# A change to a kernel

A Trainium2 kernel in raw Bass. Each change is traced through the code before it is run; then its result is given, and at the end why.

## The inputs

From the reference program:

~~~python
kernel_name = 'mk_flamingo_gated_d2_seqx_r8_3856e9'
~~~

The reference program's inputs, by name, type and shape:

~~~text
x: float32 [4, 256, 256]
ctx_512: float32 [4, 256, 64]
mask_SxS2_bk1: bool [256, 256]
mask_BxS2_bf0: bool [4, 256]
g_xattn: float32 [2]
g_ffn: float32 [2]
L0_xattn_Wq: float32 [64, 64]
L0_xattn_bq: float32 [64]
L0_xattn_Wk: float32 [64, 64]
L0_xattn_bk: float32 [64]
L0_ffn_router_w: float32 [8, 256]
L0_ffn_shared_gate: float32 [176, 256]
L0_ffn_shared_up: float32 [176, 256]
L0_ffn_shared_down: float32 [256, 176]
L0_ffn_w_gate: float32 [8, 176, 256]
L0_ffn_w_up: float32 [8, 176, 256]
L0_ffn_w_down: float32 [8, 256, 176]
L1_xattn_Wq: float32 [2048, 256]
L1_xattn_w_kc_q: float32 [16, 128, 192]
L1_xattn_w_kc_kv: float32 [16, 128, 64]
L1_xattn_W_qr: float32 [16, 192, 64]
L1_xattn_W_kr: float32 [16, 64, 64]
L1_xattn_Wo: float32 [256, 2048]
L1_ffn_Wr: float32 [256, 8]
L1_ffn_Wg: float32 [8, 256, 256]
L1_ffn_Wu: float32 [8, 256, 256]
L1_ffn_Wd: float32 [8, 256, 256]
~~~

## The kernel

This version passes the check below. Parts that the changes do not touch are left out, as marked.

~~~python
from contextlib import ExitStack
import numpy as np
import concourse.bass as bass
from concourse import mybir
ALU = mybir.AluOpType
ACT = mybir.ActivationFunctionType
F32 = mybir.dt.float32
F32R = mybir.dt.float32r
BF16 = mybir.dt.bfloat16
U8 = mybir.dt.uint8
U32 = mybir.dt.uint32
I32 = mybir.dt.int32
AX = mybir.AxisListType
P = 128
B, S, H = 4, 256, 256
T = S // P
HC = H // P
DC = 64
NE = 8
I0 = 176
NH = 16
NP = NH // 2
# ... lines 23 to 31 left out
SORTED = NE + MORE
# ... lines 33 to 35 left out
IP = 192
GU0 = 2 * HC * IP
WE0 = GU0 + 2 * H
J0 = NE + NE // 2
def take(stage, n=1):
    while n != 0:
        if next(stage, "over") == "over":
            assert n is None
            return
        n = n and n - 1
def spread(a, n, b, m):
    for _, s in sorted([((i + 0.5) / n, 0) for i in range(n)] + [((i + 0.5) / m, 1) for i in range(m)]):
        take((a, b)[s])
def run_all(attn0, fold, keys, share, dense0, plan0, tiles0, queries, body, output, ffn1_head, weights, plan, tiles):
    scores, fo, ks, d0, t0, w = attn0(), fold(), keys(), dense0(), tiles0(), weights()
# ... lines 51 to 54 left out
    take(fo)
# ... lines 56 to 59 left out
    take(fo)
# ... lines 61 to 63 left out
    take(fo)
# ... lines 65 to 67 left out
    take(fo)
    take(sh[0])
    take(d0)
    take(sh[0])
    for b in range(1, B):
        take(sh[b])
        take(d0)
        take(fo)
        take(sh[b])
        take(d0)
        take(sh[b])
        take(fo)
        take(d0)
        take(sh[b])
        take(d0)
# ... lines 83 to 104 stand in the diff
    spread(q[1], 8, o[0], 4)
    take(q[1], None)
    take(t0, None)
    take(o[0], None)
    for b in (1, 2):
        take(v[b])
        if b > 1:
            spread(v[b], 2, o[b - 1], 3)
            take(v[b])
            take(o[b - 1], None)
            spread(v[b], 3, q[b + 1], 2)
        else:
            spread(v[b], 6, q[b + 1], 2)
        take(heads[b - 1])
        spread(v[b], 5, q[b + 1], 5)
        take(heads[b - 1])
        spread(v[b], 4, q[b + 1], 5)
        take(heads[b - 1], None)
        spread(v[b], 3, q[b + 1], 3)
# ... lines 124 to 127 left out
    spread(v[3], 2, o[2], 3)
# ... lines 129 to 134 left out
    take(v[3], 2)
    take(heads[2], None)
    take(v[3])
    take(plan(), None)
# ... lines 139 to 156 stand in the diff
    ctx = ExitStack()
    with ctx:
        def sb(name, shape, dt=F32):
            return ctx.enter_context(nc.sbuf_tensor(name, shape, dt))
# ... lines 161 to 173 left out
        SG = 2 * I0 + NE
        wr1 = sb("wr1", [P, HC, NE])
        with nc.sbuf_tensor("early_go", [P, 2 * NP * H], F32) as early:
            early_go = early[:, :]
        Go = sb("Go", [P, 2, NP, H], F32R)
# ... lines 179 to 195 left out
        fT = sb("fT", [P, HC, S])
        fTb = sb("fTb", [P, HC, S], BF16)
# ... lines 198 to 255 left out
        w_qrb = folding("w_qrb", [P, NP, R])
        w_kr = folding("w_kr", [P, NP, DC])
# ... lines 258 to 263 left out
        NXIN = 4
        xin = sb("xin", [P, NXIN, H])
        xT = sb("xT", [P, 2, 2, HC * P], F32R)
# ... lines 267 to 270 left out
        ctxs = passing("ctxs", [P, 2, NP, S], F32R)
        f2s = passing("f2s", [P, 2, HC * S], F32R)
        Qs_odd = passing("Qs_odd", [P, 2, NP, S], F32R)
        Mq = passing("Mq", [P, 2, HC, NH * DC], F32R)
        with nc.sbuf_tensor("over32", [P, 2 * NP * S], F32) as over_q:
            over32 = over_q[:, :]
        Qs = [passing("Qs_even", [P, 2, NP, S], F32R), Qs_odd]
        ex = over32[:, 0:1024].rearrange("p (n t s) -> p n t s", n=2, t=T)
        egh = over32[:, 1024:4096].bitcast(BF16)
        eg, he = (egh[:, n * J0 * S:(n + 1) * J0 * S].rearrange("p (j s) -> p j s", j=J0) for n in range(2))
        mask_add = over32[:, 1024:3072].rearrange("p (n t s) -> p n t s", n=B, t=T)
        w_sgu = passing("w_sgu", [P, HC, SG])
# ... lines 283 to 285 left out
        th = passing("th", [P, T, I0])
        hs = passing("hs", [P, T, I0])
# ... lines 288 to 292 left out
        gu_all = passing("gu_all", [P, J0 * 2 * S], BF16)
        gu = gu_all[:, :].rearrange("p (j a s) -> p j a s", j=J0, a=2)
# ... lines 295 to 302 left out
        xT0 = gu_all[:, 2048:2560].rearrange("p (n c s) -> p n c s", n=2, c=HC)
        gu0 = gu_all[:, 2560:3328].rearrange("p (n a i) -> p n a i", n=2, a=2)
        eg0 = gu_all[:, 3328:3712].rearrange("p (n i) -> p n i", n=2)
        he0 = gu_all[:, 3712:4224].rearrange("p (n i) -> p n i", n=2)
# ... lines 307 to 309 left out
        f3s = sb("f3s", [P, 2, HC * S], F32R)
# ... lines 311 to 321 left out
        def w1_matrix(e, m, part):
# ... lines 323 to 325 left out
            return W1[:, at:at + 1024].rearrange("p (c a i) -> p c a i", c=HC, a=2)[:, :, m]
# ... lines 327 to 329 left out
        def flat(ap):
            return ap.rearrange("p a b -> p (a b)")
# ... lines 332 to 335 left out
        ld_xin = [sem(f"ld_xin_{n}") for n in range(NXIN)]
# ... lines 337 to 342 left out
        S_ = {}
        for n in ("pool_step mask_f mask_sum rstd_ready zero_set dve_step "
                  "rope_step kT_ready k_hi k_split stats_done f0_ready f2_ready f3_ready qk_sb qk_ready s0_ready "
                  "s0_masked max0 exp0 x1_ready x2_ready x3_ready w1_hi w1_lo "
                  "fT0_ready fT2_ready fT3_ready fT0_sb f2_hi f2_lo fT3_sb fTb_ready su_ready gu_ready gu_sb eg_exp eg_ready e1 he_ready "
# ... lines 348 to 354 stand in the diff
            S_[n] = sem(n)
        cnt = {}
        def done(ins, name, k=1):
            cnt[name] = cnt.get(name, 0) + k
            ins.then_inc(S_[name], k)
        def own(eng, name):
            eng.wait_ge(S_[name], cnt[name])
# ... lines 362 to 370 left out
        def wait_fill0(pe, i):
            if i - 2 >= J0:
                pe.wait_ge(S_["de_sb"], i - 2 - J0 + 1)
# ... lines 374 to 379 left out
        def wait_fill1(pe, b, i):
# ... lines 381 to 383 left out
            elif b == 1 and i < 2:
                pe.wait_ge(S_["y0_sb"], SORTED)
# ... lines 386 to 404 left out
        def bank_t(kind, i):
            return bank[TILE_BANKS[FILL_AT[kind, i] % 3]]
        def wait_fill_t(pe, kind, i):
            n = FILL_AT[kind, i] - 3
            if n >= 0:
                k, j = FILLS_T[n]
                if k == "x":
                    pe.wait_ge(S_["xT0_sb"], j + 1)
                elif k == "g":
                    pe.wait_ge(S_["gu0_sb"], j + 1)
                elif k == "h":
                    pe.wait_ge(S_["hT0_sb"], j + 1)
                else:
                    pe.wait_ge(S_["y0_sb"], j + 1)
            return bank_t(kind, i)
# ... lines 420 to 427 left out
        def fold_out():
            return bank[5][:, H:2 * H].rearrange("p (c k) -> p c k", c=HC)
# ... lines 430 to 441 left out
        def w1_free(eng, e):
            if e < 3:
                eng.wait_ge(S_["d0_ready"], SORTED)
                eng.wait_ge(S_["acc0_ready"], 2 * T * NS)
# ... lines 446 to 462 left out
        def _(sp):
# ... lines 464 to 473 left out
            load(sp, w_sgu[:, :, 0:I0], d["sgT"].rearrange("(c p) n -> p c n", p=P), "shared")
            load(sp, w_sgu[:, :, I0:2 * I0], d["suT"].rearrange("(c p) n -> p c n", p=P), "shared")
            load(sp, w_sgu[:, :, 2 * I0:SG], d["rwT"].rearrange("(c p) n -> p c n", p=P), "shared")
            load(sp, w_sd[:, 0, :], d["sdT"][0:P, :], "shared")
            load(sp, w_sd[0:I0 - P, 1, :], d["sdT"][P:I0, :], "shared")
# ... lines 479 to 500 left out
            def load_x0(i):
                if i == 0:
                    sp.wait_ge(S_["e_fold"], NP)
                    sp.wait_ge(scattered, PLACED)
                if i >= NXIN:
                    sp.wait_ge(S_["xT0_ready"], i - NXIN + 1)
                sp.dma_start(xin[:, i % NXIN], xs0[i * P:(i + 1) * P, :]).then_inc(ld_xin[i % NXIN], 16)
            def store_y0(i):
                sp.wait_ge(S_["y0_sb"], i + 1)
                sp.dma_start(ys0[i * P:(i + 1) * P, :], y0[:, i % 2]).then_inc(y_out[i % 2], 16)
            for i in range(NXIN):
                load_x0(i)
            for s in range(SORTED + 3):
                if s >= 3:
                    store_y0(s - 3)
                if s + NXIN < SORTED:
                    load_x0(s + NXIN)
            def load_w1(k):
                e, m = divmod(k, 3)
                if k >= NWIN:
                    sp.wait_ge(S_["w1_lo"], k - NWIN + 1)
                sp.dma_start(w_in[:, k % NWIN].rearrange("p (c i) -> p c i", c=IC),
                             d[("L1_ffn_Wg", "L1_ffn_Wu", "L1_ffn_Wd")[m]][e].rearrange("(c p) i -> p c i", p=P)).then_inc(ld_w1[k % NWIN], 16)
            def load_x(i):
                n = SORTED + i
                if i == 0:
                    sp.wait_ge(scattered, 2 * PLACED)
                if i >= NXIN:
                    sp.wait_ge(S_["xT_ready"], i - NXIN + 1)
                sp.dma_start(xin[:, n % NXIN], xs[i * P:(i + 1) * P, :]).then_inc(ld_xin[n % NXIN], 16)
            def store_y(i):
                n = SORTED + i
                sp.wait_ge(S_["y_sb"], i + 1)
                sp.dma_start(ys[i * P:(i + 1) * P, :], y[:, n % 2]).then_inc(y_out[n % 2], 16)
            for k in range(13):
# ... lines 536 to 545 stand in the diff
                if s + 6 < SORTED:
                    load_x(s + 6)
            ov = out.rearrange("b (t p) h -> p b t h", p=P)
            for t in range(T):
# ... lines 550 to 554 left out
        def _(pool):
# ... lines 556 to 562 left out
            done(pool.tensor_scalar(mask_sf[:], mask_s, MASKED, None, ALU.mult), "mask_f")
            done(pool.tensor_scalar(mask_kf, mask_k, MASKED, None, ALU.mult), "mask_f")
# ... lines 565 to 581 left out
            def w1_split(e):
                w1_free(pool, e)
                for m in range(3):
                    k = 3 * e + m
                    pool.wait_ge(S_["w1_hi"], k + 1)
                    w1_loaded(pool, k)
                    done(pool.tensor_tensor(w1_matrix(e, m, 1), w_in[:, k % NWIN].rearrange("p (c i) -> p c i", c=IC),
                                            w1_matrix(e, m, 0).bitcast(F32), ALU.subtract), "w1_lo")
            def scatter0(b):
                if b == 1:
                    pool.wait_ge(S_["slots0_ready"], 1)
                    pool.wait_ge(zeroed, 32)
                for t in range(T):
# ... lines 595 to 600 stand in the diff
                        pool.wait_ge(y_out[par], 16 * ((SORTED + 1 - par) // 2))
                for t in range(T):
                    for k in range(2):
                        n = ((b - 1) * T + t) * 2 + k
                        if n >= NGA:
                            pool.wait_ge(S_["acc0_ready"], n - NGA + 1)
# ... lines 607 to 633 left out
            def rotate():
# ... lines 635 to 640 left out
                done(pool.tensor_tensor(rv[:, :, :, 0:h2], cv[:, :, :, h2:DC], tab(sin, 0, h2), ALU.mult), "rope_step")
                done(pool.tensor_tensor(rv[:, :, :, h2:DC], cv[:, :, :, 0:h2], tab(sin, h2, h2), ALU.mult), "rope_step")
                done(pool.tensor_tensor(kvv[:, :, :, 0:DC], cv, tab(cos, 0, DC), ALU.mult), "rope_step")
# ... lines 644 to 646 left out
            rstd_of(0)
            rotate()
            load(pool, W0e[:, :, GU0:WE0], d["w0"][:, :, GU0:WE0], "w0_d")
            load(pool, perm_c[:], d["perm_c"], "w0_d")
# ... lines 651 to 659 stand in the diff
            gather0(3)
            rstd_of(2)
            rstd_of(3)
            rstd_of(0)
            w1_split(0)
            rstd_of(1)
            for e in range(1, 3):
# ... lines 667 to 675 stand in the diff
        def _(act):
            def attn0():
                loaded(act, "mask")
                done(act.activation(tgate[:], gates[:], ACT.Tanh), "act_const")
                loaded(act, "ident")
                done(act.activation(ident_b[:], ident[:], ACT.Copy), "act_const")
                done(act.activation(ident_r[:], ident[:], ACT.Copy), "act_const")
                for n in range(2):
                    done(act.activation(negmT[:, n].rearrange("p (h k) -> p h k", h=2), ident[:, 0:2, None].to_broadcast([P, 2, P]), ACT.Copy),
# ... lines 685 to 694 left out
            def share(b):
# ... lines 696 to 700 left out
                done(act.activation(flat(fT[:]), bank[0][:], ACT.Copy), "fT0_sb")
                yield
                for t in range(T):
# ... lines 704 to 706 left out
                    done(act.activation(th[:, t], bank[(3, 0)[t]][:, 0:I0], ACT.Tanh, scale=0.5), "th_ready")
# ... lines 708 to 716 left out
                done(act.activation(hsT[:, 0], bank[0][:, 0:S], ACT.Copy, scale=0.5), "hsT_sb")
                done(act.activation(hsT[0:I0 - P, 1], bank[0][0:I0 - P, S:2 * S], ACT.Copy, scale=0.5), "hsT_sb")
                yield
                yield
            def dense0():
# ... lines 722 to 725 left out
                for j in range(J0):
                    act.wait_ge(S_["gu_ready"], j + 1)
                    done(act.activation(flat(gu[:, j]), bank0(j)[:], ACT.Copy), "gu_sb")
# ... lines 729 to 731 left out
                    done(act.activation(eg[:, j], eg[:, j], ACT.Copy, bias=1.0), "eg_ready")
                    yield
                yield
                for n in range(8):
# ... lines 736 to 738 left out
                    done(act.activation(flat(de[:, n % 2]), bank0(J0 + n)[:], ACT.Copy), "de_sb")
# ... lines 740 to 743 left out
            def keys():
                yield
                for n in range(2):
                    act.wait_ge(S_["kT_ready"], n + 1)
                    for lo in (0, DC):
                        done(act.activation(Kh[lo:lo + DC, n * 512:(n + 1) * 512], bank_k(n)[0:DC, :], ACT.Copy), "k_hi")
                    yield
            def fold():
                for s in range(NP + 3):
                    if s < NP:
# ... lines 754 to 756 left out
                        act.activation(ea_s[s % 2], bank[4][:], ACT.Copy)
                        done(act.activation(eb_s[s % 2], bank[5][:, 0:H], ACT.Copy), "eb_sb")
                    if 1 <= s < NP + 1:
# ... lines 760 to 762 left out
                        done(act.activation(f_s[:, (s - 1) % 2], bank[6][:, 0:H], ACT.Copy), "f_sb")
                    if 2 <= s < NP + 2:
# ... lines 765 to 767 left out
                        done(act.activation(mt_s[:, (s - 2) % 2], bank[7][:, 0:H], ACT.Copy), "mt_sb")
                    if s >= 3:
                        act.wait_ge(S_["m_fold"], s - 2)
                        done(act.activation(m_of(0, s - 3), fold_out(), ACT.Copy), "m_hi")
                    yield
                for n in range(4):
                    act.wait_ge(S_["g_fold"], n + 1)
                    if n == 0:
                        act.wait_ge(S_["max0"], B)
                        act.wait_ge(S_["rope_step"], 5)
                    done(act.activation(flat(Go[:, 0, 2 * n:2 * n + 2]), bank_go(n)[:], ACT.Copy), "g_hi")
                    yield
# ... lines 780 to 793 stand in the diff
                        act.wait_ge(S_["gu0_ready"], s + 1)
                        if s >= 2:
                            act.wait_ge(S_["he0_ready"], s - 1)
                        done(act.activation(gu0[:, s % 2], bank_t("g", s)[:, 0:2 * IP].rearrange("p (a i) -> p a i", a=2), ACT.Copy), "gu0_sb")
                        own(act, "gu0_sb")
                        done(act.activation(eg0[:, s % 2, 0:I0], gu0[:, s % 2, 0, 0:I0], ACT.Exp, scale=-1.0), "eg0_exp")
                        own(act, "eg0_exp")
                        done(act.activation(eg0[:, s % 2, 0:I0], eg0[:, s % 2, 0:I0], ACT.Copy, bias=1.0), "eg0_ready")
                    if 2 <= s < SORTED + 2:
                        i = s - 2
                        act.wait_ge(S_["d0_ready"], i + 1)
# ... lines 805 to 812 stand in the diff
                        if i >= 2:
                            act.wait_ge(S_["d0_ready"], i - 1)
                        done(act.activation(flat(heT0[:, i % 2]), bank_t("h", i)[:, 0:2 * P], ACT.Copy), "hT0_sb")
                    yield
                for _ in range(NS):
                    yield
            def queries(b):
# ... lines 820 to 823 left out
                done(act.activation(f2s[:, 0], bank1(b, 0)[:], ACT.Copy), "f2_hi")
                yield
                for n in range(4):
# ... lines 827 to 829 left out
                    for par in range(2):
                        half = slice(DC * par, DC * par + DC)
                        done(act.activation(flat(Qs[b % 2][half, par, 2 * n:2 * n + 2]), bank1(b, FILL_Q + n)[half, :], ACT.Copy), "q_hi")
                    yield
                for _ in range(NP):
# ... lines 835 to 838 left out
                done(act.activation(negmT[0:NH, b % 2], bank1(b, FILL_MT)[0:NH, 0:S], ACT.Copy), "mT_sb")
                yield
            def body(b):
                if b == 0:
                    act.wait_ge(S_["f_fold"], NP)
                for h in range(NH + 4):
                    if h < NH:
# ... lines 846 to 849 left out
                        done(act.activation(flat(pT[:, n % 3]), bank_st(n)[:], ACT.Exp), "p_ready")
                    if h >= 7 and (h - 7) % 4 == 0:
# ... lines 852 to 855 left out
                        done(act.activation(flat(ctxs[:, 0, 2 * k:2 * k + 2]), bank[0][:], ACT.Copy), "cT_hi")
# ... lines 857 to 861 left out
            def ffn1_head(b):
# ... lines 863 to 868 left out
                done(act.activation(flat(fT[:]), bank_head(b)[:], ACT.Copy), "fT3_sb")
                if b == NS:
                    act.wait_ge(S_["o_ready"], B)
                    done(act.activation(f3s[:, 0], bank_head(b)[:], ACT.Copy), "f3_hi")
# ... lines 873 to 876 left out
            def weights():
                for e in range(NE):
                    w1_free(act, e)
                    for m in range(3):
                        k = 3 * e + m
                        w1_loaded(act, k)
                        done(act.activation(w1_matrix(e, m, 0), w_in[:, k % NWIN].rearrange("p (c i) -> p c i", c=IC), ACT.Copy), "w1_hi")
# ... lines 884 to 886 left out
            def tiles():
                def lead_x(i):
# ... lines 889 to 891 left out
                    done(act.activation(xT[:, i % 2, 0], bank_x(i)[:, 0:HC * P], ACT.Copy), "xT_hi")
# ... lines 893 to 895 left out
                for s in range(TILES + 3):
# ... lines 897 to 903 left out
                    if 2 <= s < SORTED + 2:
# ... lines 905 to 907 left out
                        done(act.activation(y[:, n % 2], bank_d(i)[:, 0:H], ACT.Copy), "y_sb")
                    if s + 2 < SORTED:
                        lead_x(s + 2)
                    if 1 <= s < TILES + 1:
# ... lines 912 to 915 left out
                        done(act.activation(hTs[:, i % 2, 0], bank_h(i), ACT.Copy), "hT1_hi")
# ... lines 917 to 920 left out
        def _(pe):
            def transpose_f(bk, rows_f, ready):
                for c in range(HC):
# ... lines 924 to 953 left out
            def share(b):
# ... lines 955 to 967 left out
                for t in range(T):
                    for c in range(HC):
# ... lines 970 to 977 left out
                for t in range(T):
                    ins = pe.transpose(bank[0][0:I0 - P, S + t * P:S + (t + 1) * P], hs[:, t, P:I0], ident[:])
# ... lines 980 to 982 left out
                for t in range(T):
                    o = bank[3][:, t * H:(t + 1) * H]
                    pe.matmul(o, hsT[:, 0, t * P:(t + 1) * P], w_sd[:, 0], start=True, stop=False)
                    ins = pe.matmul(o, hsT[0:I0 - P, 1, t * P:(t + 1) * P], w_sd[0:I0 - P, 1], start=False, stop=True)
                done(ins, "sd_ready")
                yield
            def dense0():
                pe.wait_ge(S_["fTb_ready"], 1)
                loaded(pe, "w0_gu")
                for j in range(J0):
# ... lines 993 to 999 left out
                    else:
                        parts = [(slice(DC * k, DC * k + DC), 2 * (j - NE) + k, P, IP) for k in range(2)]
                    for a in range(2):
                        for rows_at, e, lo, hi in parts:
                            for c in range(HC):
                                at = (2 * c + a) * IP
# ... lines 1006 to 1020 left out
                pe.wait_ge(S_["he_ready"], J0)
                for n in range(8):
                    t, q = n // 4, n % 4
                    bk = wait_fill0(pe, J0 + n)
# ... lines 1025 to 1033 left out
                    weigh(n)
                    yield
                yield
            def keys():
                yield
                pe.wait_ge(S_["rope_step"], 5)
                pe.wait_ge(S_["eb_sb"], NP)
                pe.wait_ge(S_["m_lo"], NP)
                for n in range(2):
                    for k in range(4):
                        ins = pe.transpose(bank_k(n)[0:DC, k * P:(k + 1) * P], kv[:, 4 * n + k, 0:DC], ident[:])
                    done(ins, "kT_ready")
                    yield
            def fold():
                def both(first):
                    return ((first + par, slice(DC * par, DC * par + DC)) for par in range(2))
                def of_q(p):
# ... lines 1051 to 1054 left out
                    if p >= 4:
                        pe.wait_ge(S_["m_lo"], p - 3)
# ... lines 1057 to 1080 left out
                def turn(p):
                    pe.wait_ge(S_["mt_sb"], p + 1)
                    pe.wait_ge(S_["eb_sb"], min(p + 4, NP))
                    if p >= NP - 3:
                        pe.wait_ge(S_["m_lo"], p)
                    for c in range(HC):
                        ins = pe.transpose(bank[5][:, H + c * P:H + (c + 1) * P], mt_s[:, p % 2, c * P:(c + 1) * P], ident[:])
                    done(ins, "m_fold")
                for s in range(NP + 3):
                    if s < NP:
                        of_q(s)
                    if 1 <= s < NP + 1:
                        of_r(s - 1)
                    if 2 <= s < NP + 2:
# ... lines 1095 to 1098 left out
                loaded(pe, "kkv_wo")
                for n in range(4):
                    if n == 0:
                        pe.wait_ge(S_["f_sb"], NP)
                    elif n == 1:
                        pe.wait_ge(S_["mt_sb"], NP)
                    elif n == 2:
                        pe.wait_ge(S_["k_split"], 4)
                    elif n == 3:
                        pe.wait_ge(S_["g_lo"], 1)
                    for j in range(2):
                        for par in range(2):
                            h = 2 * (2 * n + j) + par
                            ins = pe.matmul(bank_go(n)[par * DC:(par + 1) * DC, j * H:(j + 1) * H], w_kv[:, h], w_o[:, h],
# ... lines 1113 to 1131 left out
            def tiles0():
# ... lines 1133 to 1137 left out
                def turn_x(i):
                    pe.wait_ge(ld_xin[i % NXIN], 16 * (i // NXIN + 1))
                    bk = wait_fill_t(pe, "x", i)
                    for c in range(HC):
                        ins = pe.transpose(bk[:, c * P:(c + 1) * P], xin[:, i % NXIN, c * P:(c + 1) * P], ident[:])
                    done(ins, "xT0_ready")
                def gate_up(i):
                    pe.wait_ge(S_["xT0_sb"], i + 1)
                    bk = wait_fill_t(pe, "g", i)
                    for c in range(HC):
                        ins = pe.matmul(bk[:, 0:2 * IP], xT0[:, i % 2, c], weights_of(i, c * 2 * IP, 2 * IP), start=(c == 0), stop=(c == 1))
                    done(ins, "gu0_ready")
                def turn_h(i):
                    pe.wait_ge(S_["he0_ready"], i + 1)
                    bk = wait_fill_t(pe, "h", i)
                    pe.matmul(bk[:, 0:P], he0[:, i % 2, 0:P], ident_b[:], start=True, stop=True)
                    for lo in (0, DC):
                        ins = pe.matmul(bk[lo:lo + DC, P:2 * P], he0[:, i % 2, P:IP], ident_b[:], start=True, stop=True)
                    done(ins, "hT0_ready")
                def down(i):
                    pe.wait_ge(S_["hT0_sb"], i + 1)
                    bk = wait_fill_t(pe, "d", i)
                    for c in range(2):
# ... lines 1161 to 1166 stand in the diff
                turn_x(1)
                yield
                for s in range(SORTED + 3):
                    if s < SORTED:
                        gate_up(s)
# ... lines 1172 to 1180 left out
            def output(b):
                pe.wait_ge(S_["cT_lo"], 4 * (b + 1))
                pe.wait_ge(S_["ctx_ready"], NP * (b + 1))
                pe.wait_ge(S_["g_lo"], 4)
                if b:
                    pe.wait_ge(S_["router_sb"], B + b)
                else:
                    pe.wait_ge(S_["y0_sb"], SORTED)
                if b == B - 1:
                    pe.wait_ge(S_["table_ready"], 1)
                for n in range(3):
                    for t, pr in OUTPUT[6 * n:6 * n + 6]:
                        for k, (pc, pg) in enumerate(PARTS):
                            ins = pe.matmul(bank[3][:, t * H:(t + 1) * H], ctxs[:, pc, pr, t * P:(t + 1) * P], Go[:, pg, pr],
                                            start=(pr == 0 and k == 0), stop=(pr == NP - 1 and k == 2))
# ... lines 1196 to 1199 left out
            OUTPUT = [(t, pr) for t in range(T) for pr in range(NP)]
            def queries(b):
                yield
                pe.wait_ge(S_["f2_ready"], 2 * (b + 1))
                if b == 0:
                    pe.wait_ge(S_["m_lo"], NP)
# ... lines 1206 to 1208 left out
                for n in range(4):
                    bk = wait_fill1(pe, b, FILL_Q + n)
                    for j in range(2):
                        pr = 2 * n + j
                        steps = [(c, pm, pf) for c in range(HC) for pm, pf in PARTS]
                        for k, (c, pm, pf) in enumerate(steps):
                            ins = pe.matmul(bk[:, j * S:(j + 1) * S], Mq[:, pm, c, pr * P:(pr + 1) * P],
                                            f2s[:, pf, c * S:(c + 1) * S], start=(k == 0), stop=(k == len(steps) - 1))
                    done(ins, "q_ready")
                    yield
                for h in range(NH):
                    par, pr = h % 2, h // 2
                    bk = wait_fill1(pe, b, FILL_S + h)
                    pe.wait_ge(S_["q_split"], 8 * b + 2 * (pr // 2 + 1))
                    for t in range(T):
                        ins = pe.matmul(bk[:, t * S:(t + 1) * S], Qs[b % 2][:, par, pr, t * P:(t + 1) * P], Kh[:, b * S:(b + 1) * S],
                                        start=True, stop=True)
# ... lines 1226 to 1234 left out
            def body(b):
# ... lines 1236 to 1250 left out
                def values(h):
                    n = NH * b + h
                    pe.wait_ge(S_["p_ready"], n + 1)
                    m = NP * b + h // 2
# ... lines 1255 to 1262 left out
                def turn_ctx(k):
                    pe.wait_ge(S_["ctx_ready"], NP * b + 2 * k + 2)
# ... lines 1265 to 1268 left out
                    for j in range(2):
                        for t in range(T):
                            pr = 2 * k + j
                            ins = pe.transpose(bank[0][:, j * S + t * P:j * S + (t + 1) * P],
                                               flat(ctxn[:, t, 2 * pr:2 * pr + 2]), ident[:])
# ... lines 1274 to 1283 left out
            def ffn1_head(b):
# ... lines 1285 to 1287 left out
                if b == NS:
                    pe.wait_ge(S_["ctx_ready"], NP * B)
# ... lines 1290 to 1297 left out
                for t in range(T):
                    for c in range(HC):
# ... lines 1300 to 1311 left out
            def tiles():
                more = []
                def turn_x(i):
                    n = SORTED + i
                    pe.wait_ge(ld_xin[n % NXIN], 16 * (n // NXIN + 1))
# ... lines 1317 to 1322 left out
                    for c in range(HC):
                        ins = pe.transpose(bank_x(i)[:, c * P:(c + 1) * P], xin[:, n % NXIN, c * P:(c + 1) * P], ident[:])
# ... lines 1325 to 1330 left out
                def x_of(i, px, c):
                    if i < SORTED:
                        return xT[:, i % 2, px, c * P:(c + 1) * P]
                    at = c * S + (i - SORTED) % T * P
                    return f3s[:, px, at:at + P]
# ... lines 1336 to 1388 left out
        def _(dve):
# ... lines 1390 to 1436 left out
                    done(dve.tensor_scalar(small[:, k, 3], small[:, k, 2], tgate[:, 0:1], None, ALU.mult), "dve_step")
# ... lines 1438 to 1459 left out
            def router(lgs, n):
# ... lines 1461 to 1466 left out
                    done(dve.tensor_copy(lg[:, t], lgs[t]), "dve_step")
# ... lines 1468 to 1475 left out
                done(dve.tensor_copy(at_f[:], at[:, :, 0:2]), "dve_step")
# ... lines 1477 to 1483 left out
                    done(dve.scalar_tensor_tensor(pick[:, t], ids[:], at_f[:, t, 1:2], pick[:, t], ALU.is_equal, ALU.add), "dve_step")
                own(dve, "dve_step")
                dve.wait_ge(S_["router_exp"], n + 1)
                done(dve.tensor_reduce(rsum[:, 0], el[:], AX.X, ALU.add), "dve_step")
                done(dve.tensor_tensor(pick[:], pick[:], el[:], ALU.mult), "dve_step")
                own(dve, "dve_step")
                done(dve.reciprocal(rsum[:, 1], rsum[:, 0]), "dve_step")
                own(dve, "dve_step")
                for t in range(T):
                    done(dve.tensor_scalar(comb_b[:, t], pick[:, t], rsum[:, 1, t:t + 1], None, ALU.mult), "dve_step")
                own(dve, "dve_step")
                done(dve.tensor_copy(comb[:], comb_b[:]), "dve_step")
                own(dve, "dve_step")
            def choose0(b):
# ... lines 1498 to 1503 left out
                done(dve.tensor_tensor(picked0[:], one, el[:, :, None, :].to_broadcast([P, T, 2, NE]), ALU.mult), "dve_step")
                done(dve.tensor_reduce(rsum[:, 0], el[:], AX.X, ALU.add), "dve_step")
                own(dve, "dve_step")
                done(dve.tensor_reduce(ek0[:], picked0[:], AX.X, ALU.add), "dve_step")
                done(dve.reciprocal(rsum[:, 1], rsum[:, 0]), "dve_step")
                own(dve, "dve_step")
                for t in range(T):
                    done(dve.tensor_scalar(wk0_b[:, t], ek0[:, t], rsum[:, 1, t:t + 1], None, ALU.mult), "dve_step")
                own(dve, "dve_step")
                done(dve.tensor_copy(wk0_f[:, k], wk0_b[:]), "dve_step")
            def choose(lgs, b):
# ... lines 1515 to 1517 left out
                    done(dve.tensor_copy(lg[:, t], lgs[t]), "dve_step")
# ... lines 1519 to 1526 left out
                done(dve.tensor_copy(at_f[:], at[:, :, 0:2]), "dve_step")
# ... lines 1528 to 1533 left out
                done(dve.tensor_reduce(rsum[:, 0], el[:, :, 0:2], AX.X, ALU.add), "dve_step")
                own(dve, "dve_step")
                done(dve.reciprocal(rsum[:, 1], rsum[:, 0]), "dve_step")
                own(dve, "dve_step")
                for t in range(T):
                    done(dve.tensor_scalar(wk[:, b, t], el[:, t, 0:2], rsum[:, 1, t:t + 1], tgate_half[:], ALU.mult, ALU.mult), "dve_step")
                own(dve, "dve_step")
            def share(b):
# ... lines 1542 to 1548 left out
                for t in range(T):
# ... lines 1550 to 1552 left out
                    done(dve.scalar_tensor_tensor(hs[:, t], th[:, t], 1.0, bank[(3, 0)[t]][:, I0:2 * I0], ALU.add, ALU.mult), "hs_ready")
                router([bank[(3, 0)[t]][:, 2 * I0:SG] for t in range(T)], b)
# ... lines 1555 to 1561 left out
                done(dve.scalar_tensor_tensor(x[:, b], f[:, 0], tgate[:, 2:3], x[:, b], ALU.mult, ALU.add), "xs_ready")
                yield
            def dense0():
                def weigh_up(j):
                    done(dve.tensor_tensor(he[:, j], eg[:, j], gu[:, j, 1, :], ALU.mult), "he_ready")
                for j in range(J0 + 1):
                    if j:
                        dve.wait_ge(S_["eg_ready"], j)
                        with nc.allow_low_precision(reason="the reference rounds each step of this sigmoid to bfloat16"):
                            done(dve.reciprocal(eg[:, j - 1], eg[:, j - 1]), "e1")
# ... lines 1572 to 1574 left out
                    if j < J0:
                        yield
                own(dve, "e1")
                weigh_up(J0 - 1)
                yield
                for n in range(8):
# ... lines 1581 to 1584 left out
                    for a in range(2):
                        done(dve.tensor_scalar(cde[:, n % 2, a], de[:, n % 2, a], comb[:, t, 2 * q + a:2 * q + a + 1], None, ALU.mult),
# ... lines 1587 to 1592 left out
                done(dve.scalar_tensor_tensor(x[:, 0], rows(bank[3]), tgate[:, 2:3], x[:, 0], ALU.mult, ALU.add), "x2_ready")
                own(dve, "x2_ready")
                later_norm(0)
                yield
            def plan0():
# ... lines 1598 to 1617 stand in the diff
                        for k in range(2):
                            n = ((b - 1) * T + t) * 2 + k
                            dve.wait_ge(ld_ga[n % NGA], 16 * (n // NGA + 1))
                            done(dve.tensor_scalar(ga0[:, n % NGA], ga0[:, n % NGA], wk0_f[:, b - 1, t, k:k + 1], None, ALU.mult), "dve_step")
                    own(dve, "dve_step")
                    for k in range(2):
                        for t in range(T):
                            n = ((b - 1) * T + t) * 2 + k
                            done(dve.scalar_tensor_tensor(x[:, b, t], ga0[:, n % NGA], tgate[:, 2:3], x[:, b, t], ALU.mult, ALU.add), "acc0_ready")
                        own(dve, "acc0_ready")
                    later_norm(b)
                    yield
            def keys():
                yield
                for n in range(2):
                    dve.wait_ge(S_["k_hi"], 2 * n + 2)
                    for lo in (0, DC):
                        done(dve.tensor_tensor(Kl[lo:lo + DC, n * 512:(n + 1) * 512], bank_k(n)[0:DC, :],
                                               Kh[0:DC, n * 512:(n + 1) * 512].bitcast(F32), ALU.subtract), "k_split")
                    yield
            def fold():
                for s in range(NP + 3):
                    if s >= 3:
                        dve.wait_ge(S_["m_hi"], s - 2)
                        done(dve.tensor_tensor(m_of(1, s - 3), fold_out(), m_of(0, s - 3).bitcast(F32), ALU.subtract), "m_lo")
                    yield
                for n in range(4):
                    dve.wait_ge(S_["g_hi"], n + 1)
                    done(dve.tensor_tensor(flat(Go[:, 1, 2 * n:2 * n + 2]), bank_go(n)[:], flat(Go[:, 0, 2 * n:2 * n + 2]).bitcast(F32),
                                           ALU.subtract), "g_lo")
                    yield
            def output(b):
# ... lines 1650 to 1652 left out
                done(dve.scalar_tensor_tensor(x[:, b], rows(bank[3]), tgate[:, 1:2], x[:, b], ALU.mult, ALU.add), "x3_ready")
# ... lines 1654 to 1656 left out
            def queries(b):
# ... lines 1658 to 1664 left out
                for n in range(4):
                    pb = bank1(b, FILL_Q + n)
                    dve.wait_ge(S_["q_hi"], 8 * b + 2 * n + 2)
                    for par in range(2):
                        hi = slice(DC * par, DC * par + DC)
                        lo = slice(DC * (1 - par), DC * (1 - par) + DC)
                        done(dve.tensor_tensor(flat(Qs[b % 2][lo, par, 2 * n:2 * n + 2]), pb[hi, :],
                                               flat(Qs[b % 2][hi, par, 2 * n:2 * n + 2]).bitcast(F32), ALU.subtract), "q_split")
# ... lines 1673 to 1681 left out
            def body(b):
                def split_ctx(k):
                    dve.wait_ge(S_["cT_hi"], 4 * b + k + 1)
                    done(dve.tensor_tensor(flat(ctxs[:, 1, 2 * k:2 * k + 2]), bank[0][:],
                                           flat(ctxs[:, 0, 2 * k:2 * k + 2]).bitcast(F32), ALU.subtract), "cT_lo")
                for h in range(NH + 4):
                    if h >= 3 and h % 2 and h <= NH + 1:
                        pr = (h - 3) // 2
                        m = NP * b + pr
# ... lines 1691 to 1696 left out
                        done(dve.reciprocal(rden[:, m % 2], o[:, :, :, DC]), "dve_step")
                        own(dve, "dve_step")
                        done(dve.tensor_tensor(ctxn[:, :, 2 * pr:2 * pr + 2].rearrange("p t a d -> p a t d"), o[:, :, :, 0:DC],
                                               rden[:, m % 2, :, :, None].to_broadcast([P, 2, T, DC]), ALU.mult), "ctx_ready")
# ... lines 1701 to 1704 left out
            def ffn1_head(b):
                if b == 0:
                    dve.wait_ge(scattered, PLACED)
                    done(dve.tensor_scalar(tgate_half[:], tgate[:, 3:4], 0.5, None, ALU.mult), "dve_step")
# ... lines 1709 to 1719 left out
                if b == NS:
                    done(dve.tensor_tensor(onehot[:, b], onehot[:, b], wk[:, b, :, :, None].to_broadcast([P, T, 2, NE]), ALU.mult), "dve_step")
                    own(dve, "dve_step")
                    done(dve.tensor_tensor(comb[:], onehot[:, b, :, 0], onehot[:, b, :, 1], ALU.add), "dve_step")
# ... lines 1724 to 1727 left out
            def count_places(bk, ranked_sig, onehots, slots, slots_sig, table, table_sig, scale, shift):
# ... lines 1729 to 1736 left out
                done(dve.tensor_tensor(rank[:], places, first[:, None, 0].to_broadcast([P, n, NE]), ALU.add), "dve_step")
                own(dve, "dve_step")
                done(dve.tensor_reduce(ntile[:], full_tiles, AX.X, ALU.add), "dve_step")
                own(dve, "dve_step")
                done(dve.tensor_tensor(ncum, ntile[:, None, :].to_broadcast([P, NE, NE]), tri[:], ALU.mult), "dve_step")
                own(dve, "dve_step")
                done(dve.tensor_reduce(base[:], ncum, AX.X, ALU.add), "dve_step")
                own(dve, "dve_step")
                done(dve.tensor_tensor(jump[:], base[:], first[:, 1], ALU.add), "dve_step")
# ... lines 1746 to 1749 left out
                done(dve.tensor_tensor(rank[:], rank[:], beyond[:], ALU.add), "dve_step")
# ... lines 1751 to 1754 left out
                done(dve.tensor_reduce(slot_f[:], ranked[:], AX.X, ALU.add), "dve_step")
# ... lines 1756 to 1760 left out
                done(dve.tensor_reduce(owner[:], below, AX.X, ALU.add), "dve_step")
# ... lines 1762 to 1876 left out
~~~

## The check

Each version is built for the chip and then run in the instruction-level simulator with its race detector on. The run must end, and the outputs must be finite and agree with the reference within bounds. A version can fail by a data race, a semaphore race, a deadlock, NaN or inf, wrong values, a read of memory that it has not written, or a refusal by the build. The simulator fills memory that was never written with NaN and refuses most reads of bytes that still belong to an earlier tile. The race detector takes semaphore waits and drains, with what follows from them, as order. Queue order serves between TensorE's matmuls and transposes, except in the row-tile case below; on another engine it does not order a compute instruction's write after an earlier compute instruction's read, whatever the distance. It also counts as data races, when nothing orders them, two engines on one PSUM bank and 32-partition quadrant, reads included; two matmuls from different row tiles of one tiling mode into one bank and quadrant; and two Pool instructions in which different Q7 cores both read or both write the same 16 partitions, the cores being counted from each operand's start partition. A wait on an engine's compute instruction covers its earlier compute instructions. Most reads of SBUF or PSUM bytes last written under another tensor's name are refused, padding included.

## Change 1, to the kernel above

~~~diff
--- before.py
+++ after.py
@@ -83,22 +83,23 @@
         take(sh[b], None)
     take(plan0(), None)
     take(fo)
-    take(d0, NE + 1)
+    take(d0)
+    spread(d0, NE, fo, 4)
+    take(d0, None)
+    take(fo, None)
     take(ks, None)
-    take(d0, None)
-    spread(q[0], 6, fo, 4)
-    take(fo, None)
-    take(q[0])
+    take(q[0], 6)
     take(t0)
-    spread(q[0], 8, t0, 4)
+    spread(q[0], 8, t0, 10)
     take(q[0], None)
-    spread(v[0], 10, t0, SORTED - 1)
-    take(v[0], 3)
+    spread(t0, SORTED - 7, v[0], 6)
+    take(v[0], 5)
     take(t0)
+    take(v[0], 2)
     take(q[1])
-    take(v[0], 2)
+    take(v[0])
+    take(q[1])
     take(t0)
-    take(q[1])
     spread(v[0], 4, q[1], 4)
     take(t0)
     take(v[0], None)
@@ -139,18 +140,17 @@
     take(v[3], 3)
     take(w)
     take(v[3], None)
+    take(w, 2)
     take(o[3], None)
     t = tiles()
     take(t)
     take(w)
     take(t)
-    take(w)
     take(heads[3])
     take(t)
     take(w)
     take(heads[3])
     take(t)
-    take(w)
     take(heads[3], None)
     take(t, None)
 def flamingo(nc, d, out):
@@ -348,7 +348,7 @@
                   "router_sb router_exp th_ready hs_ready hsT_ready hsT_sb sd_ready xs_ready "
                   "d_ready de_sb cde_ready w_used y_sum e_fold eb_sb f_fold f_sb mt_fold mt_sb m_fold m_hi m_lo g_fold g_hi g_lo act_const "
                   "chosen0_ready rank0_ready slots0_ready table0_ready xT0_ready xT0_sb gu0_ready gu0_sb eg0_exp he0_ready "
-                  "hT0_ready hT0_sb eg0_ready d0_ready y0_sb acc0_ready "
+                  "hT0_ready hT0_sb eg0_ready e0_inv pad_set d0_ready y0_sb acc0_ready "
                   "q_ready q_hi q_split s_ready m_ready mT_ready mT_sb sT_ready p_ready pv_ready ctx_ready "
                   "cT_ready cT_hi cT_lo o_ready r1_ready chosen_ready rank_ready slots_ready table_ready "
                   "xT_ready xT_hi xT_lo f3_hi f3_lo gu1_ready t1_ready v1_ready h1_ready hT1_ready hT1_hi hT1_lo d1_ready y_sb acc_ready sum_ready").split():
@@ -536,10 +536,12 @@
                 load_w1(k)
             for i in range(NXIN):
                 load_x(i)
-            for k in range(13, 3 * NE):
+            for k in range(13, 18):
                 load_w1(k)
-            for i in range(NXIN, 6):
-                load_x(i)
+            for k in range(18, 3 * NE):
+                load_w1(k)
+                if k in (19, 22):
+                    load_x(NXIN + (k - 19) // 3)
             for s in range(SORTED + 3):
                 if s >= 3:
                     store_y(s - 3)
@@ -595,6 +597,12 @@
                     for k in range(2):
                         pool.indirect_dma_start(xs0, bass.IndirectOffsetOnAxis(slot0[:, (b - 1) * T + t, k:k + 1], 0),
                                                 sort_rows[:, b - 1, t], None).then_inc(scattered, 16)
+            def weigh_up0():
+                for s in range(SORTED):
+                    pool.wait_ge(S_["e0_inv"], s + 1)
+                    if s >= 2:
+                        pool.wait_ge(S_["hT0_ready"], s - 1)
+                    done(pool.tensor_tensor(he0[:, s % 2, 0:I0], eg0[:, s % 2, 0:I0], gu0[:, s % 2, 1, 0:I0], ALU.mult), "he0_ready")
             def gather0(b):
                 if b == 1:
                     for par in range(2):
@@ -651,9 +659,10 @@
             for b in range(1, B):
                 rstd_of(b)
             scatter0(1)
+            scatter0(2)
             rstd_of(0)
-            scatter0(2)
             scatter0(3)
+            weigh_up0()
             gather0(1)
             gather0(2)
             rstd_of(1)
@@ -667,9 +676,10 @@
                 w1_split(e)
             rstd_of(2)
             scatter()
-            w1_split(3)
+            for e in range(3, 6):
+                w1_split(e)
             rstd_of(3)
-            for e in range(4, NE):
+            for e in range(6, NE):
                 w1_split(e)
             gather()
         @block.scalar
@@ -780,14 +790,6 @@
             def plan0():
                 yield
             def tiles0():
-                def x_of(i):
-                    act.wait_ge(S_["xT0_ready"], i + 1)
-                    if i >= 2:
-                        act.wait_ge(S_["gu0_ready"], i - 1)
-                    done(act.activation(flat(xT0[:, i % 2]), bank_t("x", i)[:, 0:HC * P], ACT.Copy), "xT0_sb")
-                act.wait_ge(S_["he_ready"], J0)
-                x_of(0)
-                x_of(1)
                 yield
                 for s in range(SORTED + 3):
                     if s < SORTED:
@@ -805,8 +807,6 @@
                         if i >= 2:
                             act.wait_ge(y_out[i % 2], 16 * (i // 2))
                         done(act.activation(y0[:, i % 2], bank_t("d", i)[:, 0:H], ACT.Copy), "y0_sb")
-                    if s + 2 < SORTED:
-                        x_of(s + 2)
                     if 1 <= s < SORTED + 1:
                         i = s - 1
                         act.wait_ge(S_["hT0_ready"], i + 1)
@@ -1161,6 +1161,7 @@
                         ins = pe.matmul(bk[:, 0:H], heT0[:, i % 2, c], weights_of(i, GU0 + c * H, H), start=(c == 0), stop=(c == 1))
                     done(ins, "d0_ready")
                 more.extend(read_table(w_at0, "table0_ready", WE0))
+                pe.wait_ge(S_["pad_set"], 2)
                 pe.wait_ge(S_["g_lo"], 4)
                 pe.wait_ge(S_["x2_ready"], 1)
                 turn_x(0)
@@ -1598,20 +1599,25 @@
                 count_places(bank[0], "rank0_ready", onehot0, slot0, "slots0_ready", w_at0, "table0_ready", float(WE0), 0.0)
                 yield
             def tiles0():
+                def x_of(i):
+                    dve.wait_ge(S_["xT0_ready"], i + 1)
+                    if i >= 2:
+                        dve.wait_ge(S_["gu0_ready"], i - 1)
+                    done(dve.tensor_copy(flat(xT0[:, i % 2]), bank_t("x", i)[:, 0:HC * P]), "xT0_sb")
+                dve.wait_ge(S_["he_ready"], J0)
                 for n in range(2):
-                    done(dve.memset(he0[:, n, I0:IP], 0.0), "dve_step")
-                own(dve, "dve_step")
+                    done(dve.memset(he0[:, n, I0:IP], 0.0), "pad_set")
+                x_of(0)
+                x_of(1)
                 yield
                 for s in range(SORTED + 3):
+                    if s + 2 < SORTED:
+                        x_of(s + 2)
                     if s < SORTED:
                         e = eg0[:, s % 2, 0:I0]
                         dve.wait_ge(S_["eg0_ready"], s + 1)
                         with nc.allow_low_precision(reason="the reference rounds each step of this sigmoid to bfloat16"):
-                            done(dve.reciprocal(e, e), "dve_step")
-                        own(dve, "dve_step")
-                        if s >= 2:
-                            dve.wait_ge(S_["hT0_ready"], s - 1)
-                        done(dve.tensor_tensor(he0[:, s % 2, 0:I0], e, gu0[:, s % 2, 1, 0:I0], ALU.mult), "he0_ready")
+                            done(dve.reciprocal(e, e), "e0_inv")
                     yield
                 for b in range(1, B):
                     for t in range(T):
~~~

### Trace

1. Hunks in order.
- run_all, first part: the last four `fo` steps now run beside `d0`, before `take(ks, None)`. `q[0]`, `t0`, `v[0]` and `q[1]` are regrouped.
- run_all, last part: two `take(w)` move earlier, before `o[3]`.
- Semaphore list: adds `e0_inv` and `pad_set`.
- sp: `load_x(4)` and `load_x(5)` move in among the `load_w1` calls.
- Pool: new `weigh_up0` writes he0 from eg0 and gu0. `scatter0(2)` goes ahead of `rstd_of(0)`, and `w1_split(4)` and `w1_split(5)` go ahead of `rstd_of(3)`.
- ACT: loses `x_of` (xT0).
- PE: gains `pe.wait_ge(S_["pad_set"], 2)`.
- DVE: gains `x_of`, the pad memsets on `pad_set` and the reciprocal on `e0_inv`; it loses the product.

2. Step counts of the first hunk. `fold` on ACT and DVE yields NP + 3 = 11 times in the s loop, then 4 times in the n loop, 15 in all. The passing order had `take(fo)`, later `spread(q[0], 6, fo, 4)`, then `take(fo, None)`. `take` with a number asserts if the generator ends (`assert n is None`), so at least 4 steps remained at the spread and at most 11 had been taken. The new `spread(d0, NE, fo, 4)` starts from that same count. If 11 had been taken, the four steps are g_fold n = 0, 1, 2, 3; if fewer, `take(fo, None)` finishes the rest before `ks`. Either way all four g_fold steps now precede `take(ks, None)`.

3. Does a g_fold step depend on `keys`? PE's n loop reads:
- n = 0: `pe.wait_ge(S_["f_sb"], NP)`
- n = 1: `pe.wait_ge(S_["mt_sb"], NP)`
- n = 2: `pe.wait_ge(S_["k_split"], 4)`
- n = 3: `pe.wait_ge(S_["g_lo"], 1)`

The n = 2 wait names a product of `keys`. The only printed increments of k_split are in DVE's `keys`: two n times two lo, 4 in all. So a value of 4 needs both trips of that loop.

4. What do those increments need? DVE's `keys` has `dve.wait_ge(S_["k_hi"], 2 * n + 2)`, so 2 and then 4. ACT's `keys` increments k_hi twice per n after `act.wait_ge(S_["kT_ready"], n + 1)`. kT_ready comes from PE's `keys`: `done(ins, "kT_ready")` after four transposes into bank_k(n). The chain to PE's n = 2 g_fold matmuls is therefore kT_ready 2 (PE), k_hi 4 (ACT), k_split 4 (DVE).

5. Could PE's `keys` body have been issued earlier, in the left-out lines 51 to 67? Its first step only yields, so an early `take(ks)` could pass that one. The next step has `pe.wait_ge(S_["m_lo"], NP)`, that is 8, ahead of its transposes. DVE gives m_lo 8 in its s = 10 step, the eleventh, after ACT's m_hi 8, which follows fold work of that last step.
By step 2 no more than 11 `fo` steps are taken through the printed `take(fo)` after `plan0`. The eleventh can only be that take or a later one, since some `fo` take precedes the spread at that point and the total is at most 11. Between it and the new spread stands only `take(d0)`. So the kT_ready transposes were not issued before the g_fold steps.

6. Run PE's queue by hand. After `take(fo)`: one `d0` step, then eight `d0` steps mixed with g_fold 0, 1, 2, 3.
- g_fold 0: f_sb reaches 8 from the finished s loop, so it passes.
- g_fold 1: mt_sb 8 is also met.
- g_fold 2: PE halts at k_split >= 4, with k_split at 0.

The kT_ready transposes lie behind this wait in the same PE stream. The TensorE reorder window of the Trainium skill's page on matmul and the clock gate only pulls weight loads ahead; matmuls stay in program order, and a transpose is a matmul. Nothing can raise kT_ready, so ACT's and DVE's `keys` never proceed either.
In the passing order, `take(ks, None)` came before the fo spread and the same wait was satisfiable. The diff touches neither the wait nor `keys`.

7. Do ACT and DVE offer another route? ACT's g_hi n waits g_fold n + 1, so ACT stops at g_fold 3 before reaching its `keys`. DVE stops at g_hi 3. Both `keys` bodies lie behind those points too. The ring is closed on three engines.

8. The he0 move to Pool. he0, eg0 and gu0 are SBUF, so the operands are legal for Pool. Pool waits e0_inv s + 1. The DVE reciprocal behind it waited eg0_ready, and on ACT that follows gu0_sb through `own(act, "gu0_sb")`, so gu0 is written. The reuse of he0 is guarded by `pool.wait_ge(S_["hT0_ready"], s - 1)`. For s = 2 that is 1, which is turn_h(0), the read of slot 0.
ACT's next gu0 and eg0 writes wait he0_ready s - 1, now from Pool, and that covers the Pool read. This hand-over is sound.

9. The pads. he0 columns 176 to 191 are set by DVE with pad_set 1 and 2. PE waits 2 before the first turn_h, so the reads have a writer under the same name.

10. x_of on DVE. It copies PSUM to the bf16 xT0 in SBUF, a legal form for VectorE. It waits xT0_ready i + 1 and, from i = 2, gu0_ready i - 1. PE's gate_up(i) waits xT0_sb i + 1. At DVE step s, x_of(s + 2) is placed ahead of the reciprocal of s and needs turn_x(s + 2) and gate_up(s). The PE lines placing turn_x, 1172 to 1180, are left out, so that order is not settled here. The removed ACT `he_ready` wait reappears on DVE.

11. sp. k = 18 to 23 with load_x(4) at 19 and load_x(5) at 22: (19 - 19) // 3 = 0 gives 4, and (22 - 19) // 3 = 1 gives 5. All loads are still issued once. load_x(4) waits xT_ready 1, so later w1 loads may wait on tiles; the tile steps come later in the run than the halt above.

12. Weighing. The only certain fault is the wait ring at g_fold n = 2. It holds on every schedule and comes before tiles0 begins. The open points of steps 10 and 11 are met later. The forecast is a deadlock: PE should stop at k_split with ACT and DVE behind it, and the run should not end.

Verdict before the run: it deadlocks (chance of passing: 3 in 100).

### Result

The version deadlocked.

~~~text
DeadlockException: Deadlock detected!
simulate(): machine quiescent with 42 timeline(s) still parked — deadlock:
  core 0 I-2354: parked on SemWait { wait: SyncWait { sync_type: semaphore, id: 145, ant_name: Some("k_split"), wait_mode: sem_ge_imm, wait_value: Some(4), wait_reg: None }, receive_overhead_ns: 29 }
  core 0 I-365: parked on SemWait { wait: SyncWait { sync_type: semaphore, id: 146, ant_name: Some("stats_done"), wait_mode: sem_ge_imm, wait_value: Some(36), wait_reg: None }, receive_overhead_ns: 8 }
  core 0 I-6467: parked on SemWait { wait: SyncWait { sync_type: semaphore, id: 199, ant_name: Some("g_hi"), wait_mode: sem_ge_imm, wait_value: 
~~~

## Trying a fix

Steps 3 to 7 found this. The message's `k_split` wait for 4 is PE's at g_fold n = 2; the truncated `g_hi` line fits DVE behind it. A repair must run `keys` after the last fold-loop step and before the new spread, which then keeps `fo` beside `d0`.

~~~diff
--- before.py
+++ after.py
@@ -85,8 +85,8 @@
     take(fo)
     take(d0)
+    take(ks, None)
     spread(d0, NE, fo, 4)
     take(d0, None)
     take(fo, None)
-    take(ks, None)
     take(q[0], 6)
     take(t0)
~~~

`keys` waits for `rope_step` 5, `eb_sb` 8 and `m_lo` 8, all supplied before the spread, so `k_split` reaches 4 ahead of g_fold n = 2. The risk is that the key banks or `Kh` share storage with early dense steps through left-out lines, or that the regrouped `tiles0` hides a second fault. The printed waits of `keys` name only rotation and fold work, and the tile hand-overs look closed, so a pass is likely. Chance of passing: 84 in 100.

The patched version passed the check.

The run confirms that `take(ks, None)` ahead of the spread ends the wait ring and that the storage risk named in the forecast did not show; the patched version was not run on a chip. The patch cures the fault by issue order alone, with no wait added. The place before the spread is not the only one that the printed waits allow, as the try had it: `keys` has to be issued after the last fold-loop step and before the g_fold n = 2 step, whose wait needs it. All four last `fo` steps still run beside `d0`; only `keys` no longer follows the nine `d0` steps. No hunk of the change was tested alone.

## Why change 1 failed

The deciding rule comes from the code: a wait cannot be met by work queued behind it on the same engine. Matmuls and transposes keep program order on TensorE, so a chip would hang too (not run). Before the change, `take(ks, None)` stood ahead of the `fo` spread, so the transposes of `keys` were already issued when PE came to its n == 2 wait.

The trace in hindsight. The forecast of a deadlock was right, and steps 3 to 6 decided it. Step 5 is loose where it bounds the eleventh `fo` step. The passing kernel narrows it: PE's `keys` waits there for `m_lo` at NP with the last `fo` steps still to come, so all eleven loop steps had been taken. Steps 10 and 11 rested partly on left-out lines; the patched version keeps both changes and passes, so those open points are closed for the simulator only.

To carry over. When a change to raw engine streams moves one group of steps ahead of another, list every wait in the moved group and check that the increments it needs are not issued behind it on the same engine, directly or through other engines.
